# A change to a kernel

A Trainium2 kernel in Tile for eight cores. Each change is traced through the code before it is run; then its result is given, and at the end why.

## The inputs

From the reference program:

~~~python
kernel_name = 'mk_sandwich_d1_jaxref_r4_2e5e98'
~~~

The reference program's inputs, by name, type and shape, before any split over the cores:

~~~text
L0_attn_hidden: bfloat16 [8, 512, 256]
L0_attn_norm1_w: bfloat16 [256]
L0_attn_norm2_w: bfloat16 [256]
L0_attn_g_wq: bfloat16 [256, 256]
L0_attn_g_kv_down: bfloat16 [256, 64]
L0_attn_g_k_up: bfloat16 [64, 64]
L0_attn_g_v_up: bfloat16 [64, 64]
L0_attn_g_wo: bfloat16 [256, 256]
L0_attn_l_wq: bfloat16 [256, 256]
L0_attn_l_wk: bfloat16 [256, 64]
L0_attn_l_wv: bfloat16 [256, 64]
L0_attn_l_wo: bfloat16 [256, 256]
L0_ffn_gate_w: bfloat16 [256, 8]
L0_ffn_w1: bfloat16 [8, 256, 1024]
L0_ffn_w2: bfloat16 [8, 1024, 256]
L0_ffn_w3: bfloat16 [8, 256, 1024]
~~~

## The kernel

This version passes the check below. Parts that the changes do not touch are left out, as marked.

~~~python
from contextlib import ExitStack
import numpy as np
import ml_dtypes
from concourse import mybir
import concourse.bass as bass
from concourse.replica_groups import (
    PhysicalAddress,
    get_dma_mask_from_physical,
    logical_to_physical_core_id,
)
F = mybir.dt.float32
R = mybir.dt.float32r
B = mybir.dt.bfloat16
# ... lines 14 to 19 left out
def _consts():
# ... lines 21 to 29 left out
    tabs = np.zeros((128, 1024), np.float32)
    for li, base in enumerate((1e6, 1e4)):
        inv = (1.0 / np.float32(base) ** (np.arange(0, 16, 2, dtype=np.float32) / np.float32(16))).astype(np.float32)
# ... lines 33 to 38 left out
        tabs[:, 512 * li : 512 * li + 512] = np.tile(tab, (4, 1))
# ... lines 40 to 52 left out
    return f, sel, tabs, m.astype(ml_dtypes.bfloat16)
def kernel(tc, ins, outs):
    nc = tc.nc
    cf, cs_, ctb, cm = _consts()
    cf_d = nc.inline_tensor(cf, name="cst_f")
    csel_d = nc.inline_tensor(cs_, name="cst_s")
    ctab_d = nc.inline_tensor(ctb, name="cst_t")
    cm_d = nc.inline_tensor(cm, name="cst_m")
    I = {k[3:]: v for k, v in ins.items()}
    G, V, S, T = nc.gpsimd, nc.vector, nc.scalar, nc.tensor
    with ExitStack() as es:
        P = es.enter_context(tc.sbuf_pool(name="sb", bufs=1))
# ... lines 65 to 68 left out
        every = D.tile([NCH, 8, 128 * CW, 256], B, name="every", addr_space="Local")
        cc = es.enter_context(tc.collective(replica_groups=[list(range(8))], shared_outs=[every[:]], sems=NCH))
        x = P.tile([128, 4, 256], B, name="x")
        mk = P.tile([128, 1002], B, name="mk")
        w1 = P.tile([128, 8, 2, 1024], B, name="w1")
        w3 = P.tile([128, 8, 2, 1024], B, name="w3")
        w2 = P.tile([128, 8, 8, 256], B, name="w2")
        gw_b = P.tile([128, 2, 8], B, name="gw_b")
        bias = P.tile([128, 4], F, name="bias")
        tmp4 = P.tile([128, 4], F, name="tmp4")
        tmp4b = P.tile([128, 4], F, name="tmp4b")
        h = P.tile([128, 4, 256], F, name="h")
        xn = P.tile([128, 4, 256], F, name="xn")
        xsb = P.tile([128, 4, 256], B, name="xsb")
        posm = P.tile([128, 4, 8], F, name="posm")
        pg = P.tile([128, 2, 4, 8], B, name="pg")
        iop = P.tile([128, 2], F, name="iop")
        scr = D.tile([8, 2, 512], B, name="scr", addr_space="Local")
        yo = P.tile([128, 4, 256], B, name="yo")
        fl = P.tile([128, 8], F, name="fl")
        good = P.tile([128, 8], F, name="good")
        flag = P.tile([1, 1], mybir.dt.int32, name="flag")
        V.memset(bias[:, 0:1], 1e-5)
        V.memset(bias[:, 1:2], 1e-6)
        V.memset(bias[:, 2:3], -4.0)
        V.memset(bias[:, 3:4], 1e-11)
        V.memset(fl[:], 0.0)
        def attention(safe):
            with ExitStack() as ph:
                attention_body(safe, ph)
        def attention_body(safe, ph):
            sfx = "r" if safe else ""
            Q = ph.enter_context(tc.sbuf_pool(name="at" + sfx, bufs=1))
            Q2 = ph.enter_context(tc.sbuf_pool(name="at2" + sfx, bufs=2))
            PS = ph.enter_context(tc.psum_pool(name="ps" + sfx, bufs=1))
# ... lines 104 to 132 stand in the diff
                    nc.sync.dma_start(out=wo_b[32 * g : 32 * g + 32, li], in_=I[nm][64 * g : 64 * g + 64, :].rearrange("(pr r) n -> r pr n", r=32))
            nc.sync.dma_start(out=nw[:, 1, :], in_=I["attn_norm2_w"][:].rearrange("(k p) -> p k", p=128))
            nc.sync.dma_start(out=wq_b[:, 1], in_=I["attn_l_wq"][:, :].rearrange("(k p) n -> p k n", p=128))
            lkv_b = Q.tile([128, 2, 2, 64], B, name="lkv_b")
            nc.sync.dma_start(out=lkv_b[:, 0], in_=I["attn_l_wk"][:, :].rearrange("(k p) n -> p k n", p=128))
            nc.sync.dma_start(out=lkv_b[:, 1], in_=I["attn_l_wv"][:, :].rearrange("(k p) n -> p k n", p=128))
            if not safe:
                nc.sync.dma_start(out=gw_b[:], in_=I["ffn_gate_w"][:, :].rearrange("(k p) e -> p k e", p=128))
                for e in range(8):
# ... lines 142 to 173 stand in the diff
                dr = d[:, :, :, 1].rearrange("p a n (i two) -> p a n i two", two=2)
                sr = src.rearrange("p a n (i two) -> p a n i two", two=2)
                for w in range(2):
                    G.tensor_copy(dr[:, :, :, :, w], sr[:, :, :, :, 1 - w])
            def wq_build(li):
                rotcols(
                    wqc[:, li].rearrange("p t k (g c) -> p t (k g) c", g=4),
                    wq_b[:, li].rearrange("p k (g t d) -> p t (k g) d", g=4, t=4),
                )
# ... lines 183 to 215 stand in the diff
                am = Q.tile([128, 3, 128], F, name="am")
                G.memset(am[:], 0.0)
                for g in range(4):
                    G.memset(am[32 * g : 32 * g + 1, 1], 1.0)
                G.tensor_copy(onerow[:], am[:, 1])
                G.affine_select(out=am[:, 2], in_=am[:, 0], pattern=[[1, 128]], compare_op=ALU.is_ge, fill=-1e30, base=-65, channel_multiplier=-1)
                G.affine_select(out=am[:, 0], in_=am[:, 0], pattern=[[-1, 128]], compare_op=ALU.is_ge, fill=-1e30, base=0, channel_multiplier=1)
                G.affine_select(out=am[:, 1], in_=am[:, 0], pattern=[[1, 128]], compare_op=ALU.is_ge, fill=-1e30, base=63, channel_multiplier=-1)
            def row_maxima(li, qcr, t):
                cols = Q.tile([128, 4, 128], F, name="mxc", tag="mxc")
                V.memset(cols[:], 0.0)
                for i in range(4):
                    for g in range(4):
                        r = slice(32 * g, 32 * g + 32)
                        k0 = 0 if li == 0 else max(0, 128 * i - 128)
                        n = 128 * i + 128 - k0
                        ps = acc()
                        T.matmul(ps[:, 0:n], qcr[r, t, 128 * i : 128 * i + 128], qcr[r, 4, k0 : k0 + n], start=True, stop=True)
                        sm = Q2.tile([128, 512], F, name="sm", tag="sm", bufs=1)
                        if n > 128 and li == 0:
                            V.tensor_copy(sm[:, 0 : n - 128], ps[:, 0 : n - 128])
                        elif n > 128:
                            V.tensor_add(sm[:, 0:128], ps[:, 0:128], am[:, 2])
                        V.tensor_add(sm[:, n - 128 : n], ps[:, n - 128 : n], am[:, li])
                        V.tensor_reduce(out=cols[:, i, 32 * g : 32 * g + 1], in_=sm[:, 0:n], axis=AX.X, op=ALU.max)
                pt = acc()
                for i in range(4):
                    T.transpose(pt[:, 128 * i : 128 * i + 128], cols[:, i], ident)
                negmax = Q.tile([128, 512], R, name="negmax", tag="negmax")
# ... lines 245 to 262 stand in the diff
                kb = acc()
# ... lines 264 to 269 stand in the diff
                def square(t):
# ... lines 271 to 280 stand in the diff
                    rt = Q.tile([32, 512], F, name="rt" + nm)
                    rs = Q.tile([32, 512], R, name="rs" + nm)
                    S.activation(out=rt[:], in_=ss[0:32], func=ACT.Ln, bias=bias[0:32, 1:2])
                    S.activation(out=rs[:], in_=rt[:], func=ACT.Exp, scale=-0.5)
                    return rs
                def bcast(t, rs):
                    bc = acc()
                    T.matmul(bc[:], sel[0:20, t], rs[0:20], start=True, stop=True)
# ... lines 289 to 350 stand in the diff
                segs = ((0,), (1,), (2, 3)) if li == 0 else ((0, 1), (2, 3))
                NS = len(segs)
                nd = {}
                negmax = {}
                def score(t, si, blk, pt):
                    js = segs[si]
                    if safe and si == 0 and blk == 0:
                        negmax[t] = row_maxima(li, qcr, t)
                    sc = big()
                    o = 0
                    for j in js:
                        for b in range(2):
                            r = slice(64 * blk + 32 * b, 64 * blk + 32 * b + 32)
                            T.matmul(sc[:, b, o : o + wid[j]], qcr[r, 4, 128 * j : 128 * j + 128], qcr[r, t, 128 * j : 128 * j + wid[j]], start=True, stop=not safe)
                            if safe:
                                T.matmul(sc[:, b, o : o + wid[j]], onerow[r, :], negmax[t][r, 128 * j : 128 * j + wid[j]], start=False, stop=True)
                        o += wid[j]
                    S.activation(out=pt[:, 2 * blk : 2 * blk + 2, 0:o], in_=sc[:, :, 0:o], **EXP)
                def mask(si, pt):
                    js = segs[si]
                    if li == 0 and len(js) == 1:
                        pm, m = pt[:, :, 0:128], mk[:, 0:128].unsqueeze(1).to_broadcast([128, 4, 128])
                    elif li == 0:
                        pm = pt[:].rearrange("p g (u c) -> p g u c", u=2)[:, :, :, 0:128]
                        m = mk[:, 0:128].unsqueeze(1).unsqueeze(1).to_broadcast([128, 4, 2, 128])
                    elif si == 0:
                        pm = pt[:].rearrange("p g (u c) -> p g u c", u=2)
                        m = mk[:, 128:320].unsqueeze(1).unsqueeze(1).to_broadcast([128, 4, 2, 192])
                    else:
                        pm, m = pt[:, :, 0:320], mk[:, 128:448].unsqueeze(1).to_broadcast([128, 4, 320])
                    V.tensor_mul(pm, pm, m)
                def pv(t, si, pt, i):
                    pr, tt = t // 2, t % 2
                    if (tt, si, i) == (0, 0, 0):
                        nd[pr] = (ndt(), ndt())
                    lo = 16 if tt == 0 else 0
                    o = 0
                    for j in segs[si]:
                        q0, w = 128 * j, wid[j]
                        for g in range(4):
                            lhs = vp[:, li, j, g, lo : lo + 32] if i == 1 else onp[:, lo : lo + 32]
                            T.matmul(nd[pr][i][32 * g : 32 * g + 32, q0 : q0 + w], lhs, pt[:, g, o : o + w], start=(tt, j) == (0, 0), stop=(tt, j) == (1, 3), skip_group_check=True)
                        o += w
                lds = [Q2.tile([128, 512], F, name="ld", tag="ld", bufs=2) for _ in range(2)]
                def guard(pr):
                    if not safe:
                        V.tensor_reduce(out=fl[:, 2 * li + pr : 2 * li + pr + 1], in_=lds[pr][:], axis=AX.X, op=ALU.max, apply_absolute_value=True)
                def finish(pr, c0, c1):
                    den, num = nd[pr]
                    ld = lds[pr]
                    rec = Q2.tile([128, 512], F, name="rec", bufs=1)
                    S.activation(out=ld[:, c0:c1], in_=den[:, c0:c1], func=ACT.Ln)
                    S.activation(out=rec[:, c0:c1], in_=ld[:, c0:c1], func=ACT.Exp, scale=-1.0)
                    V.tensor_mul(at[:, pr, c0:c1], num[:, c0:c1], rec[:, c0:c1])
                LAG = 0 if safe else 2
                steps = [(t, si) for t in range(4) for si in range(NS)]
                pts = {}
                for n in range(len(steps) + LAG):
                    old = steps[n - LAG] if n >= LAG else None
                    if n < len(steps):
                        t, si = steps[n]
                        pt = pts[n] = Q2.tile([128, 4, 512 if li == 0 else 384], B, name="pt", tag="pt", bufs=2 if safe else 4)
                        score(t, si, 0, pt)
                    if old and not safe:
# ... lines 415 to 427 stand in the diff
                            pv(*old, pts[n - LAG], 0)
                        pv(*old, pts[n - LAG], 1)
# ... lines 430 to 475 stand in the diff
                gw = Q.tile([128, 2, 8], R, name="gw")
                G.tensor_copy(gw[:], gw_b[:])
# ... lines 478 to 487 stand in the diff
                    mv, r, n, tm = (lnw[k + which] for k in ("mv", "r", "n", "t"))
                    sl = slice(2 * half, 2 * half + 2)
                    G.tensor_scalar(n[:, sl], mv[:, sl, 0], -1.0, None, ALU.mult)
                    G.tensor_mul(n[:, sl], n[:, sl], r[:, sl])
                    for t in range(2 * half, 2 * half + 2):
                        S.activation(out=xm[:, t], in_=x[:, t], func=ACT.Identity, bias=lnw["n1"][:, t : t + 1])
                def residual_half(half):
                    for t in range(2 * half, 2 * half + 2):
                        V.scalar_tensor_tensor(h[:, t], h[:, t], lnw["r1"][:, t : t + 1], xm[:, t], ALU.mult, ALU.add)
                def norm_half(half):
                    for t in range(2 * half, 2 * half + 2):
                        V.tensor_scalar(xn[:, t], h[:, t], lnw["mv2"][:, t, 0:1], lnw["r2"][:, t : t + 1], ALU.subtract, ALU.mult)
                        G.tensor_copy(xsb[:, t], xn[:, t])
                def trans_half(half):
                    ps = acc()
                    for kt in range(2):
                        for t in range(2):
                            T.transpose(ps[:, 256 * kt + 128 * t : 256 * kt + 128 * t + 128], xn[:, 2 * half + t, 128 * kt : 128 * kt + 128], ident)
                    S.activation(out=xsT[:, half], in_=ps[:].rearrange("p (k c) -> p k c", k=2), func=ACT.Copy)
                def half_done(half):
# ... lines 508 to 514 stand in the diff
                stats_half(h, "2", 1)
                norm_half(0)
                trans_half(0)
                norm_half(1)
                trans_half(1)
                pl = acc()
                for t in range(4):
                    for kt in range(2):
                        T.matmul(pl[:, 8 * t : 8 * t + 8], xsT[:, t // 2, kt, 128 * (t % 2) : 128 * (t % 2) + 128], gw[:, kt], start=kt == 0, stop=kt == 1)
                mx = Q.tile([128, 4, 8], F, name="mx")
                mi = Q.tile([128, 4, 8], mybir.dt.uint32, name="mi")
                lg = Q.tile([128, 4, 8], F, name="lg")
                guard1(1)
                V.tensor_copy(lg[:], pl[:, 0:32].rearrange("p (t e) -> p t e", t=4))
                for t in range(4):
                    V.max(out=mx[:, t], in_=lg[:, t])
                for t in range(4):
                    V.max_index(out=mi[:, t], in_max=mx[:, t], in_values=lg[:, t])
                mif = Q.tile([128, 4, 2], F, name="mif")
                V.tensor_copy(mif[:], mi[:, :, 0:2])
                iota8 = mk[:, 992:1000].unsqueeze(1).to_broadcast([128, 4, 8])
                oh1 = Q.tile([128, 4, 8], F, name="oh1")
                oh2 = Q.tile([128, 4, 8], F, name="oh2")
                V.tensor_tensor(oh1[:], iota8, mif[:, :, 0:1].to_broadcast([128, 4, 8]), ALU.is_equal)
                V.tensor_tensor(oh2[:], iota8, mif[:, :, 1:2].to_broadcast([128, 4, 8]), ALU.is_equal)
                selb = Q.tile([128, 4, 8], B, name="selb")
                V.tensor_add(selb[:], oh1[:], oh2[:])
                pp = acc()
                T.matmul(pp[:, 0:32], mk[:, 448:576], selb[:].rearrange("p t e -> p (t e)"), start=True, stop=False, skip_group_check=True)
                for u in range(3):
                    T.matmul(pp[:, 8 * u + 8 : 32].rearrange("p (t e) -> p t e", e=8), mk[:, 576:704], selb[:, u : u + 1].to_broadcast([128, 3 - u, 8]), start=False, stop=u == 2, skip_group_check=True)
                dl = Q.tile([128, 4, 1], F, name="dl")
                V.tensor_sub(dl[:], mx[:, :, 1:2], mx[:, :, 0:1])
                S.activation(out=dl[:], in_=dl[:], func=ACT.Exp)
                V.scalar_tensor_tensor(posm[:], pp[:, 0:32].rearrange("p (t e) -> p t e", t=4), 1.0, selb[:], ALU.add, ALU.mult)
                g1 = Q.tile([128, 4, 1], F, name="g1")
                G.tensor_scalar(g1[:], dl[:], 1.0, None, ALU.add)
                V.reciprocal(g1[:], g1[:])
                G.tensor_mul(dl[:], dl[:], g1[:])
                G.tensor_mul(oh1[:], oh1[:], g1[:].to_broadcast([128, 4, 8]))
                G.tensor_mul(oh2[:], oh2[:], dl[:].to_broadcast([128, 4, 8]))
                G.tensor_add(pg[:, 1], oh1[:], oh2[:])
        def rsq(out, in_, beps, tmp, scale=1.0):
            S.activation(out=tmp, in_=in_, func=ACT.Ln, bias=beps, scale=scale)
            S.activation(out=out, in_=tmp, func=ACT.Exp, scale=-0.5)
        def raise_flag(W2, PA):
# ... lines 561 to 563 left out
            one = W2.tile([128, 1], F, name="one", bufs=1)
            V.memset(one[:], 1.0)
            ps = PA.tile([128, 257], F, name="yp", tag="m", bufs=2)
            T.matmul(ps[0:1, 0:5], one[:], good[:, 0:5], start=True, stop=True)
            fs = W2.tile([1, 1], F, name="fs", bufs=1)
            V.tensor_reduce(out=fs[:], in_=ps[0:1, 0:5], axis=AX.X, op=ALU.add)
            V.tensor_copy(flag[:], fs[:])
        def experts(safe):
            with ExitStack() as xs:
                experts_body(safe, xs)
        def experts_body(safe, xs):
            sfx = "r" if safe else ""
            W2 = xs.enter_context(tc.sbuf_pool(name="wk" + sfx, bufs=2, reuse_waits="tile"))
            PA = xs.enter_context(tc.psum_pool(name="pa" + sfx, bufs=1))
            oacc = [PA.tile([128, 2, 256], F, name="oacc%d" % i) for i in range(2)]
            CAP = 160
            ib = mk[:, 704:832]
            def combine(ct, yb, first, last):
                for t in range(4):
                    T.matmul(oacc[t // 2][:, t % 2], ct[:, 128 * t : 128 * t + 128], yb[:], start=first and t % 2 == 0, stop=last, skip_group_check=True)
            def window():
                xgs, hts, cts = {}, {}, {}
                rows = W2.tile([128, 8, 2, 512], B, name="rows", bufs=1)
                rowq = W2.tile([128, 2, 2, 512], B, name="rowq", bufs=1)
                def gather(e):
                    oh = W2.tile([128, 4, CAP], B, name="oh", tag="oh", bufs=3)
# ... lines 590 to 592 left out
                    for kt in range(2):
                        for t in range(4):
                            T.matmul(xg[:, kt], xsb[:, t, 128 * kt : 128 * kt + 128], oh[:, t], start=t == 0, stop=t == 3)
                    xgs[e] = W2.tile([128, 2, CAP], B, name="xgb", tag="xgb", bufs=3)
                    S.activation(out=xgs[e][:], in_=xg[:], func=ACT.Copy)
                def spread():
                    G.tensor_copy(pg[:, 0], posm[:])
                    tp = PA.tile([64, 128], B, name="tp", tag="m", bufs=2)
                    T.transpose(tp[:], pg[:].rearrange("p w t e -> p (w t e)"), ib)
                    tps = W2.tile([64, 128], B, name="tps", bufs=1)
                    S.activation(out=tps[:], in_=tp[:], func=ACT.Copy)
                    for w in range(2):
                        nc.sync.dma_start(out=scr[:, w].rearrange("e (t c) -> t e c", t=4), in_=tps[32 * w : 32 * w + 32, :])
                    for e0, e1 in ((0, 1), (1, 4)):
                        nc.sync.dma_start(out=rows[:, e0:e1], in_=scr[e0:e1].rearrange("(a e) w c -> a e w c", a=1).to_broadcast([128, e1 - e0, 2, 512]))
                    for k in range(4):
                        nc.sync.dma_start(
                            out=rowq[32 * k : 32 * k + 32].rearrange("p q w c -> p q (w c)"),
                            in_=scr[:].rearrange("(a q k) w c -> k a q (w c)", a=1, k=4)[k].to_broadcast([32, 2, 1024]),
                        )
                    nc.sync.dma_start(out=rows[:, 4:8], in_=scr[4:8].rearrange("(a e) w c -> a e w c", a=1).to_broadcast([128, 4, 2, 512]))
                def up(e):
                    hT = hts[e] = W2.tile([128, 8, CAP], B, name="hT", tag="hT", bufs=8)
                    for f0 in (0, 3, 6):
                        nf = min(3, 8 - f0)
                        pa = PA.tile([128, 3, CAP], F, name="pa", tag="pa", bufs=2)
                        pb = PA.tile([128, 3, CAP], F, name="pb", tag="pb", bufs=2)
                        for dst, w in ((pa, w1), (pb, w3)):
                            for f in range(nf):
                                for kt in range(2):
                                    c0 = 128 * (f0 + f)
                                    T.matmul(dst[:, f], w[:, e, kt, c0 : c0 + 128], xgs[e][:, kt], start=kt == 0, stop=kt == 1)
                        sa = W2.tile([128, 3, CAP], B, name="sa")
                        S.activation(out=sa[:, 0:nf], in_=pa[:, 0:nf], func=ACT.Silu)
                        V.tensor_mul(hT[:, f0 : f0 + nf], sa[:, 0:nf], pb[:, 0:nf])
                def gated(row, col):
                    ct = W2.tile([128, 512], B, name="ct", tag="ct", bufs=3)
                    V.scalar_tensor_tensor(ct[:], row[:, 0], iop[:, col : col + 1], row[:, 1], ALU.is_equal, ALU.mult)
                    return ct
                def down(e):
                    ct = gated(rows[:, e], 0)
                    yp = PA.tile([128, 256], F, name="yp", tag="m", bufs=2)
                    for f in range(8):
                        T.matmul(yp[:], hts[e][:, f, 0:128], w2[:, e, f], start=f == 0, stop=f == 7)
                    yb = W2.tile([128, 256], B, name="yb")
                    S.activation(out=yb[:], in_=yp[:], func=ACT.Copy)
                    return ct, yb
                def down_rest(q):
                    ct = gated(rowq[:, q], 1)
                    yp = PA.tile([128, 256], F, name="yp", tag="m", bufs=2)
                    for f in range(8):
                        for k in range(4):
                            T.matmul(yp[32 * k : 32 * k + 32, :], hts[4 * q + k][:, f, 128:160], w2[:, 4 * q + k, f], start=f == 0, stop=f == 7, skip_group_check=True)
                    yb = W2.tile([128, 256], B, name="yb")
                    S.activation(out=yb[:], in_=yp[:], func=ACT.Copy)
# ... lines 648 to 653 left out
                for e in range(8):
# ... lines 655 to 658 left out
                    if e == 6:
                        tc.keep_in_program_order(S.preload_act_table_set("natural_log_exp_and_others"))
                    if todo:
                        combine(*todo.pop(0), e == 1 and not safe, False)
                    todo.append(down(e))
                    if e == 2 and not safe:
                        raise_flag(W2, PA)
                    if e in (4, 7):
                        todo.append(down_rest(e // 5))
                while todo:
                    a = todo.pop(0)
                    combine(*a, False, not todo and not safe)
            tc.keep_in_program_order(S.preload_act_table_set("silu_and_others"))
            if not safe:
                with tc.manual_schedule(engines={mybir.EngineType.PE}):
                    window()
            else:
                zt = W2.tile([128, 512], B, name="zt", bufs=1)
                V.memset(zt[:], 0.0)
                for i in range(2):
                    T.matmul(oacc[i][:].rearrange("p t d -> p (t d)"), zt[:, 0:128], zt[:], start=True, stop=False, skip_group_check=True)
# ... lines 680 to 685 left out
            for c in range(2):
                sl = slice(2 * c, 2 * c + 2)
                for t in range(2 * c, 2 * c + 2):
                    st = W2.tile([128, V.BN_STATS_DIM], F, name="bnst")
# ... lines 690 to 693 left out
            for c in range(2):
                sl = slice(2 * c, 2 * c + 2)
# ... lines 696 to 705 left out
        for arm in tc.SwitchCoreId([mybir.EngineType.Pool]):
            r = arm.logical % 8
            node = arm.pa.node_id
            dst = logical_to_physical_core_id(arm.logical - r, node)
            pa = PhysicalAddress.from_phys(dst, node_id=node)
# ... lines 711 to 733 left out
~~~

## The check

Each version is built for the chip and then run in the instruction-level simulator with its race detector on. The run must end, and the outputs must be finite and agree with the reference within bounds. A version can fail by a data race, a semaphore race, a deadlock, NaN or inf, wrong values, a read of memory that it has not written, or a refusal by the build. The simulator fills memory that was never written with NaN and refuses most reads of bytes that still belong to an earlier tile. Tile gives a tile its slot at its first write; tiles of one tag take their slots in the order in which the code first writes them, while other ready work may be reordered; a deadlock over slots is found when the kernel is built.

## Change 1, to the kernel above

~~~diff
--- before.py
+++ after.py
@@ -104,29 +104,36 @@
             big = lambda: PS.tile([128, 2, 512], F, name="big", tag="big", bufs=2)
             acc = lambda: PS.tile([128, 512], F, name="acc", tag="acc", bufs=2)
             ndt = lambda: PS.tile([128, 512], F, name="nd", tag="nd", bufs=2)
+            wm = Q.tile([128, 128], B, name="wm")
+            V.memset(wm[:], 0.5)
+            identF = Q.tile([128, 128], F, name="identF")
+            ib0 = Q.tile([128, 128], B, name="ib0")
+            G.memset(identF[:], 0.0)
+            G.affine_select(out=identF[:], in_=identF[:], pattern=[[-1, 128]], compare_op=ALU.not_equal, fill=1.0, base=0, channel_multiplier=1)
+            G.tensor_copy(ib0[:], identF[:])
             S.preload_act_table_set("natural_log_exp_and_others")
             xv = I["attn_hidden"][0].rearrange("(t p) d -> p t d", p=128)
             if not safe:
                 nc.sync.dma_start(out=x[:, 0:2], in_=xv[:, 0:2])
                 S.dma_start(out=x[:, 2:4], in_=xv[:, 2:4])
-            wq_b = Q.tile([128, 2, 2, 256], B, name="wq_b")
-            nc.sync.dma_start(out=wq_b[:, 0], in_=I["attn_g_wq"][:, :].rearrange("(k p) n -> p k n", p=128))
-            cs = Q.tile([128, 512], R, name="cs")
-            G.dma_start(out=cs[:], in_=cf_d[:, :])
             kvd_b = Q.tile([128, 2, 64], B, name="kvd_b")
             nc.sync.dma_start(out=kvd_b[:], in_=I["attn_g_kv_down"][:, :].rearrange("(k p) n -> p k n", p=128))
-            nw = Q.tile([128, 2, 2], B, name="nw")
-            nc.sync.dma_start(out=nw[:, 0, :], in_=I["attn_norm1_w"][:].rearrange("(k p) -> p k", p=128))
+            wq_b = Q.tile([128, 2, 2, 256], B, name="wq_b")
+            S.dma_start(out=wq_b[:, 0], in_=I["attn_g_wq"][:, :].rearrange("(k p) n -> p k n", p=128))
             up_b = Q.tile([64, 2, 64], B, name="up_b")
             nc.sync.dma_start(out=up_b[:, 0, :], in_=I["attn_g_k_up"][:, :])
             nc.sync.dma_start(out=up_b[:, 1, :], in_=I["attn_g_v_up"][:, :])
+            nw = Q.tile([128, 2, 2], B, name="nw")
+            nc.sync.dma_start(out=nw[:, 0, :], in_=I["attn_norm1_w"][:].rearrange("(k p) -> p k", p=128))
+            cs = Q.tile([128, 384], R, name="cs")
+            G.dma_start(out=cs[:], in_=cf_d[:, 128:512])
             tabs = Q.tile([128, 2, 512], F, name="tabs")
             S.dma_start(out=tabs[:, 0], in_=ctab_d[:, 0:512])
             sel = Q.tile([32, 5, 128], R, name="sel")
             G.dma_start(out=sel[:], in_=csel_d[:, :].rearrange("p (t c) -> p t c", t=5))
             if not safe:
                 S.dma_start(out=mk[:], in_=cm_d[:, :])
-            S.dma_start(out=tabs[:, 1], in_=ctab_d[:, 512:1024])
+            nc.sync.dma_start(out=tabs[:, 1], in_=ctab_d[:, 512:1024])
             wo_b = Q.tile([128, 2, 2, 256], B, name="wo_b")
             for li, nm in enumerate(("attn_g_wo", "attn_l_wo")):
                 for g in range(4):
@@ -142,32 +149,28 @@
                     nc.sync.dma_start(out=w1[:, e], in_=I["ffn_w1"][e].rearrange("(k p) f -> p k f", p=128))
                     nc.sync.dma_start(out=w3[:, e], in_=I["ffn_w3"][e].rearrange("(k p) f -> p k f", p=128))
                     nc.sync.dma_start(out=w2[:, e], in_=I["ffn_w2"][e].rearrange("(k p) d -> p k d", p=128))
-            wm = Q.tile([128, 128], B, name="wm")
-            V.memset(wm[:], 0.5)
+            ident = identF[:]
+            zsum = cs[:, 0:256]
+            psm = cs[:, 256:384]
+            nwf = Q.tile([128, 2, 2], F, name="nwf")
+            wqc = Q.tile([128, 2, 4, 2, 128], R, name="wqc")
+            kupv = Q.tile([64, 256], R, name="kupv")
+            kvdT = Q.tile([64, 256], R, name="kvdT")
+            wkv = Q.tile([128, 2, 256], R, name="wkv")
+            wkc = Q.tile([128, 2, 128], R, name="wkc")
+            wv = Q.tile([128, 2, 64], R, name="wv")
+            wo = Q.tile([128, 2, 2, 256], R, name="wo")
+            vp = Q.tile([128, 2, 4, 4, 48], B, name="vp")
+            onp = Q.tile([128, 48], B, name="onp")
+            V.memset(vp[:], 0.0)
+            V.memset(onp[:], 0.0)
+            V.memset(onp[:, 16:32], 1.0)
+            G.tensor_copy(kupv[:, 192:256], vp[0:64, 0, 0, 0:2, 0:32])
             def warm(n):
                 if not safe:
                     ps = acc()
                     for _ in range(n):
                         T.matmul(ps[:], wm[:], wm[:].unsqueeze(1).to_broadcast([128, 4, 128]), start=True, stop=True)
-            ident = cs[:, 0:128].bitcast(F)
-            zsum = cs[:, 128:384]
-            psm = cs[:, 384:512]
-            nwf = Q.tile([128, 2, 2], F, name="nwf")
-            wqc = Q.tile([128, 2, 4, 2, 128], R, name="wqc")
-            kvd = Q.tile([128, 2, 128], R, name="kvd")
-            kupc = Q.tile([64, 128], R, name="kupc")
-            vup = Q.tile([64, 64], R, name="vup")
-            wkc = Q.tile([128, 2, 128], R, name="wkc")
-            wv = Q.tile([128, 2, 64], R, name="wv")
-            wo = Q.tile([128, 2, 2, 256], R, name="wo")
-            zz = Q.tile([128, 2, 64], F, name="zz")
-            vp = Q.tile([128, 2, 4, 4, 48], B, name="vp")
-            onp = Q.tile([128, 48], B, name="onp")
-            G.memset(zz[:], 0.0)
-            G.memset(vp[:], 0.0)
-            G.memset(onp[:], 0.0)
-            G.memset(onp[:, 16:32], 1.0)
-            G.tensor_copy(kvd[:, :, 64:128], zz[:])
             def rotcols(dst, src):
                 d = dst.rearrange("p a n (h c) -> p a n h c", h=2)
                 G.tensor_copy(d[:, :, :, 0], src)
@@ -183,33 +186,37 @@
             def v4(ap):
                 return ap.rearrange("p (a g c) -> p a g c", a=1, g=4)
             epsI = Q.tile([128, 128], R, name="epsI")
-            G.tensor_scalar(epsI[:], cs[:, 0:128].bitcast(F), 1e-6, None, ALU.mult)
+            G.tensor_scalar(epsI[:], identF[:], 1e-6, None, ALU.mult)
+            rotcols(v4(kupv[:, 0:128]), v4(up_b[:, 0]))
+            G.tensor_copy(kupv[:, 128:192], up_b[:, 1])
+            G.tensor_copy(nwf[:, 0], nw[:, 0])
             wq_build(0)
-            G.tensor_copy(kvd[:, :, 0:64], kvd_b[:])
-            G.tensor_copy(nwf[:, 0], nw[:, 0])
-            rotcols(v4(kupc[:]), v4(up_b[:, 0]))
-            G.tensor_copy(vup[:], up_b[:, 1])
-            G.tensor_copy(wo[:, 0], wo_b[:, 0])
-            def ln_stats(src, nm):
-                mv = Q.tile([128, 4, 2], F, name=nm + "_mv")
-                for t in range(4):
-                    st = Q2.tile([128, V.BN_STATS_DIM], F, name="bnst")
-                    V.bn_stats(out=st[:], in_=src[:, t, :])
-                    V.bn_aggr(out=mv[:, t, :], in_=st[:])
-                return mv
-            mv = ln_stats(x, "ln0")
+            mv = Q.tile([128, 4, 2], F, name="ln0_mv")
+            nm = Q.tile([128, 4], F, name="nm")
             eb = Q.tile([128, 4], F, name="eb")
             ebr = Q.tile([128, 4, 128], R, name="ebr")
             rv = Q.tile([128, 4], F, name="rv")
             rstd = Q.tile([128, 4], F, name="rstd0")
-            for t in range(4):
-                V.tensor_scalar(xn[:, t], x[:, t], mv[:, t, 0:1], None, ALU.subtract)
+            def pair_stats(out, ins):
+                sts = [Q2.tile([128, V.BN_STATS_DIM], F, name="bnst%d" % i, tag="bnst%d" % i) for i in range(len(ins))]
+                for st, a in zip(sts, ins):
+                    V.bn_stats(out=st[:], in_=a)
+                for st, o in zip(sts, out):
+                    V.bn_aggr(out=o, in_=st[:])
+            for half in range(2):
+                ts = (2 * half, 2 * half + 1)
+                pair_stats([mv[:, t, :] for t in ts], [x[:, t, :] for t in ts])
+                V.tensor_scalar(nm[:, ts[0] : ts[1] + 1], mv[:, ts[0] : ts[1] + 1, 0], -1.0, None, ALU.mult)
+                V.tensor_scalar(xn[:, ts[0]], x[:, ts[0]], mv[:, ts[0], 0:1], None, ALU.subtract)
+                S.activation(out=xn[:, ts[1]], in_=x[:, ts[1]], func=ACT.Identity, bias=nm[:, ts[1] : ts[1] + 1])
             G.tensor_scalar(eb[:], mv[:, :, 1], 1.0 + 1e-6, 1e-11, ALU.mult, ALU.add)
             G.tensor_copy(ebr[:], eb[:].unsqueeze(2).to_broadcast([128, 4, 128]))
-            rsq(rv[:], mv[:, :, 1], bias[:, 3:4], tmp4b[:], 1.0 + 1e-6)
-            rsq(rstd[:], mv[:, :, 1], bias[:, 0:1], tmp4[:])
-            for t in range(4):
-                G.tensor_scalar(h[:, t], xn[:, t], rstd[:, t : t + 1], None, ALU.mult)
+            G.tensor_copy(wo[:, 0], wo_b[:, 0])
+            def late_setup():
+                rsq(rv[:], mv[:, :, 1], bias[:, 3:4], tmp4b[:], 1.0 + 1e-6)
+                rsq(rstd[:], mv[:, :, 1], bias[:, 0:1], tmp4[:])
+                for t in range(4):
+                    G.tensor_scalar(h[:, t], xn[:, t], rstd[:, t : t + 1], None, ALU.mult)
             onerow = am = None
             if safe:
                 onerow = Q.tile([128, 128], R, name="onerow")
@@ -245,18 +252,32 @@
                 V.tensor_scalar(negmax[:], pt[:], -1.0, None, ALU.mult)
                 return negmax
             EXP = dict(func=ACT.Exp, bias=0.0 if safe else bias[:, 2:3], scale=0.25)
-            def layer(li, src, h, after_xt=None, done=None):
-                xt = Q.tile([128, 2, 512], R, name="xt", tag="xt")
-                if li == 0:
-                    warm(11)
-                pst = [acc(), acc()]
-                for t in range(4):
-                    for kt in range(2):
-                        T.transpose(pst[kt][:, 128 * t : 128 * t + 128], src[:, t, 128 * kt : 128 * kt + 128], ident)
-                S.activation(out=xt[:, 0], in_=pst[0][:], func=ACT.Copy, scale=nwf[:, li, 0:1])
-                if after_xt:
-                    after_xt()
-                V.tensor_scalar(xt[:, 1], pst[1][:], nwf[:, li, 1:2], None, ALU.mult)
+            def fold_kv():
+                pk = acc()
+                for kt in range(2):
+                    T.matmul(pk[0:64, 128 * kt : 128 * kt + 128], kvd_b[:, kt], ib0[:], start=True, stop=True)
+                S.activation(out=kvdT[:], in_=pk[0:64, 0:256], func=ACT.Copy)
+                return acc
+            def fold_kv2():
+                pw = acc()
+                for kt in range(2):
+                    T.matmul(pw[:, 256 * kt : 256 * kt + 256], kvdT[:, 128 * kt : 128 * kt + 128], kupv[:], start=True, stop=True)
+                S.activation(out=wkv[:].rearrange("p k c -> p (k c)"), in_=pw[:], func=ACT.Copy)
+            def xt_half(li, xt, src, half):
+                one = li == 1 and half == 0
+                pa = acc() if half == 0 else ndt()
+                pb = pa if one else acc() if half == 0 else ndt()
+                ob = 256 if one else 0
+                for t2 in range(2):
+                    for kt, (p, o) in enumerate(((pa, 0), (pb, ob))):
+                        T.transpose(p[:, o + 128 * t2 : o + 128 * t2 + 128], src[:, 2 * half + t2, 128 * kt : 128 * kt + 128], ident)
+                c = slice(256 * half, 256 * half + 256)
+                S.activation(out=xt[:, 0, c], in_=pa[:, 0:256], func=ACT.Copy, scale=nwf[:, li, 0:1])
+                if one:
+                    S.activation(out=xt[:, 1, c], in_=pb[:, ob : ob + 256], func=ACT.Copy, scale=nwf[:, li, 1:2])
+                else:
+                    V.tensor_scalar(xt[:, 1, c], pb[:, 0:256], nwf[:, li, 1:2], None, ALU.mult)
+            def layer(li, xt, h, tail):
                 tab = tabs[:, li]
                 qcr = Q.tile([128, 5, 512], R, name="qc", tag="qc")
                 qc = qcr[:].bitcast(F)
@@ -264,6 +285,7 @@
                 misc = big()
                 q23 = big()
                 qb = [ndt()[:], ndt()[:], q23[:, 0], q23[:, 1]]
+                wk_, wv_ = (wkv[:, :, 0:128], wkv[:, :, 128:192]) if li == 0 else (wkc[:], wv[:])
                 def qproj(t):
                     for kt in range(2):
                         T.matmul(qb[t], wqc[:, li, t, kt], xt[:, kt], start=kt == 0, stop=kt == 1)
@@ -271,10 +293,10 @@
                     sq = Q2.tile([128, 512], R, name="sq", tag="sq", bufs=3)
                     S.activation(out=sq[:], in_=kb[:] if t == 4 else qb[t], func=ACT.Square)
                     return sq
-                def meansq(dst, t, sq, first, last):
-                    if first:
-                        for u in range(4):
-                            T.matmul(dst[:, 128 * u : 128 * u + 128], ebr[:, u], epsI[:], start=u == 0, stop=False, skip_group_check=True)
+                def epssq(dst):
+                    for u in range(4):
+                        T.matmul(dst[:, 128 * u : 128 * u + 128], ebr[:, u], epsI[:], start=u == 0, stop=False, skip_group_check=True)
+                def meansq(dst, t, sq, last):
                     off = 128 - 4 * t
                     T.matmul(dst, zsum[:, off : off + 128], sq[:], start=False, stop=last, skip_group_check=True)
                 def rsqrt_rows(ss, nm):
@@ -289,62 +311,52 @@
                     return bc
                 def rope(t):
                     V.tensor_mul(qcr[:, t], qb[t], tab)
-                psl = latT = None
-                if li == 0:
-                    psl = acc()
-                    for kt in range(2):
-                        T.matmul(psl[:], kvd[:, kt], xt[:, kt], start=kt == 0, stop=kt == 1)
-                    latT = Q.tile([64, 512], R, name="latT")
-                    S.activation(out=latT[:], in_=psl[0:64], func=ACT.Copy)
-                    qproj(0)
-                    T.matmul(kb[:], kupc[:], latT[:], start=True, stop=True)
-                else:
-                    for kt in range(2):
-                        T.matmul(kb[:], wkc[:, kt], xt[:, kt], start=kt == 0, stop=kt == 1)
-                    qproj(0)
+                for kt in range(2):
+                    T.matmul(kb[:], wk_[:, kt], xt[:, kt], start=kt == 0, stop=kt == 1)
+                qproj(0)
                 qproj(1)
                 kc = Q2.tile([128, 512], R, name="kc", bufs=1)
-                sq0 = [(0, square(0))]
+                sq4 = square(4)
                 V.tensor_mul(kc[:], kb[:], tab)
-                sq0.append((4, square(4)))
+                sq0 = square(0)
                 rope(0)
-                sq0.append((1, square(1)))
+                ssa, psv = misc[:, 0], misc[:, 1]
+                epssq(ssa)
+                meansq(ssa, 4, sq4, False)
+                meansq(ssa, 0, sq0, True)
                 kr = acc()
                 T.matmul(kr[:], psm, kc[:], start=True, stop=True)
+                rsa = rsqrt_rows(ssa, "a")
+                V.tensor_copy(qcr[:, 4], kr[:])
                 qproj(2)
-                ssa = misc[:, 0]
-                for n, (t, sq) in enumerate(sq0):
-                    meansq(ssa, t, sq, n == 0, n == 2)
-                rsa = rsqrt_rows(ssa, "a")
-                if li == 1:
-                    guard0(1)
+                qproj(3)
+                sq2 = [(1, square(1))]
+                rope(1)
+                for t in range(4):
+                    for kt in range(2):
+                        T.matmul(psv[:, 64 * t : 64 * t + 64], xt[:, kt, 128 * t : 128 * t + 128], wv_[:, kt], start=kt == 0, stop=kt == 1)
+                if li == 0:
+                    late_setup()
+                else:
                     rsq(rv[:], ss1[:], bias[:, 1:2], tmp4[:])
-                V.tensor_copy(qcr[:, 4], kr[:])
-                qproj(3)
-                sq2 = [(2, square(2)), (3, square(3))]
-                psv = misc[:, 1]
-                for t in range(4):
-                    if li == 0:
-                        T.matmul(psv[:, 64 * t : 64 * t + 64], latT[:, 128 * t : 128 * t + 128], vup[:], start=True, stop=True)
-                    else:
-                        for kt in range(2):
-                            T.matmul(psv[:, 64 * t : 64 * t + 64], xt[:, kt, 128 * t : 128 * t + 128], wv[:, kt], start=kt == 0, stop=kt == 1)
+                sq2 += [(2, square(2)), (3, square(3))]
+                bcs = [bcast(t, rsa) for t in (4, 0)]
+                V.tensor_mul(qcr[:, 4, 0:256], qc[:, 4, 0:256], bcs[0][:, 0:256])
+                V.tensor_mul(qcr[:, 0], qc[:, 0], bcs[1][:])
+                V.tensor_mul(qcr[:, 4, 256:512], qc[:, 4, 256:512], bcs[0][:, 256:512])
                 V.tensor_tensor(vp[:, li, :, :, 16:32], psv[:, 0:256].rearrange("p (t g d) -> p t g d", t=4, g=4), rv[:].unsqueeze(2).unsqueeze(3).to_broadcast([128, 4, 4, 16]), ALU.mult)
-                for t in (4, 0):
-                    bc = bcast(t, rsa)
-                    V.tensor_mul(qcr[:, t], qc[:, t], bc[:])
-                rope(1)
                 rope(2)
                 rope(3)
                 ssb = None
                 rsb = None
                 if safe:
                     ssb = acc()
-                    for m_, (t_, sq) in enumerate(sq2):
-                        meansq(ssb[:], t_, sq, m_ == 0, m_ == 1)
+                    epssq(ssb[:])
+                    for t_, sq in sq2:
+                        meansq(ssb[:], t_, sq, t_ == 3)
                     rsb = rsqrt_rows(ssb, "b")
                     for t in (1, 2, 3):
-                        bc = bcast(t, rsa if t == 1 else rsb)
+                        bc = bcast(t, rsb)
                         V.tensor_mul(qcr[:, t], qc[:, t], bc[:])
                 at = Q.tile([128, 2, 512], R, name="at", tag="at")
                 wid = (512, 384, 256, 128) if li == 0 else (192, 192, 192, 128)
@@ -415,13 +427,14 @@
                         pv(*old, pts[n - LAG], 0)
                     if n == 0 and not safe:
                         ssb = acc()
-                        for m_, (t_, sq) in enumerate(sq2):
-                            meansq(ssb[:], t_, sq, m_ == 0, m_ == 1)
+                        epssq(ssb[:])
+                        for t_, sq in sq2:
+                            meansq(ssb[:], t_, sq, t_ == 3)
                     if n < len(steps):
                         score(t, si, 1, pt)
                         mask(si, pt)
-                    if n == 0 and not safe:
-                        bc = bcast(1, rsa)
+                    if n == 1 and not safe:
+                        bc = bcast(1, rsb)
                         V.tensor_mul(qcr[:, 1], qc[:, 1], bc[:])
                     if old:
                         if safe:
@@ -430,46 +443,60 @@
                         if old == (1, NS - 1):
                             finish(0, 0, 512)
                             guard(0)
+                        if old == (3, NS - 2):
+                            finish(1, 0, 256)
                     if n == 0 and not safe:
                         rsb = rsqrt_rows(ssb, "b")
-                    warm(1 + li)
                     if n < len(steps) and t in (1, 2) and si == 0 and not safe:
                         bc = bcast(t + 1, rsb)
                         V.tensor_mul(qcr[:, t + 1], qc[:, t + 1], bc[:])
-                pos = []
-                for half in range(2):
-                    finish(1, 256 * half, 256 * half + 256)
+                def project(half):
                     po = acc()
-                    if half == 0:
-                        for _ in range(0 if safe else 4):
-                            T.matmul(po[:], wm[:], wm[:].unsqueeze(1).to_broadcast([128, 4, 128]), start=True, stop=True, skip_group_check=True)
-                    pos.append(po)
                     for t2 in range(2):
                         t = 2 * half + t2
                         for pr in range(2):
                             T.matmul(po[:, 256 * t2 : 256 * t2 + 256], at[:, pr, 128 * t : 128 * t + 128], wo[:, li, pr], start=pr == 0, stop=pr == 1)
-                for half in range(2):
-                    V.tensor_add(h[:, 2 * half : 2 * half + 2], h[:, 2 * half : 2 * half + 2], pos[half][:].rearrange("p (t d) -> p t d", t=2))
-                    if done:
-                        done(half)
+                    sl = slice(2 * half, 2 * half + 2)
+                    V.tensor_add(h[:, sl], h[:, sl], po[:].rearrange("p (t d) -> p t d", t=2))
+                project(0)
+                finish(1, 256, 512)
+                tail(0)
+                if li == 0:
+                    guard(1)
+                project(1)
+                tail(1)
                 return guard
             ENG = {mybir.EngineType.PE, mybir.EngineType.Activation, mybir.EngineType.DVE}
             with tc.manual_schedule(engines=ENG):
-                guard0 = layer(0, xn, h)
+                warm(8)
+                xt0 = Q.tile([128, 2, 512], R, name="xt", tag="xt")
+                fold_kv()
+                xt_half(0, xt0, xn, 0)
+                fold_kv2()
+                xt_half(0, xt0, xn, 1)
+                nxt = {}
+                ss1 = Q.tile([128, 4], F, name="ss1")
+                sqj = Q.tile([128, 256], B, name="sqj")
+                eb1 = Q.tile([128, 4], F, name="eb1")
+                def to_layer1(half):
+                    if half == 0:
+                        nxt["xt"] = Q.tile([128, 2, 512], R, name="xt", tag="xt")
+                    xt_half(1, nxt["xt"], h, half)
+                    sl = slice(2 * half, 2 * half + 2)
+                    for t in range(2 * half, 2 * half + 2):
+                        if half == 0:
+                            S.activation(out=sqj[:], in_=h[:, t], func=ACT.Square, scale=1.0 / 16.0, accum_out=ss1[:, t : t + 1])
+                        else:
+                            V.scalar_tensor_tensor(sqj[:], h[:, t], 1.0 / 256.0, h[:, t], ALU.mult, ALU.mult, accum_out=ss1[:, t : t + 1])
+                    G.tensor_scalar(eb1[:, sl], ss1[:, sl], 1e-6, None, ALU.add)
+                    G.tensor_copy(ebr[:, sl], eb1[:, sl].unsqueeze(2).to_broadcast([128, 2, 128]))
+                G.tensor_copy(nwf[:, 1], nw[:, 1])
+                layer(0, xt0, h, to_layer1)
                 wq_build(1)
                 for kt in range(2):
                     rotcols(v4(wkc[:, kt]), v4(lkv_b[:, 0, kt]))
                 G.tensor_copy(wv[:], lkv_b[:, 1])
-                G.tensor_copy(nwf[:, 1], nw[:, 1])
                 G.tensor_copy(wo[:, 1], wo_b[:, 1])
-                ss1 = Q.tile([128, 4], F, name="ss1")
-                sqj = Q.tile([128, 256], B, name="sqj")
-                eb1 = Q.tile([128, 4], F, name="eb1")
-                def stats():
-                    for t in range(4):
-                        V.scalar_tensor_tensor(sqj[:], h[:, t], 1.0 / 256.0, h[:, t], ALU.mult, ALU.mult, accum_out=ss1[:, t : t + 1])
-                    G.tensor_scalar(eb1[:], ss1[:], 1e-6, None, ALU.add)
-                    G.tensor_copy(ebr[:], eb1[:].unsqueeze(2).to_broadcast([128, 4, 128]))
                 lnw = {k: Q.tile([128, 4, 2] if k[:2] == "mv" else [128, 4], F, name="ln" + k) for k in ("mv1", "mv2", "r1", "r2", "n1", "n2", "t1", "t2")}
                 xm = Q.tile([128, 4, 256], F, name="xm", tag="qc")
                 xsT = Q.tile([128, 2, 2, 256], R, name="xsT", tag="xt")
@@ -478,10 +505,8 @@
                 def stats_half(src, which, half):
                     mv, r, n, tm = (lnw[k + which] for k in ("mv", "r", "n", "t"))
                     sl = slice(2 * half, 2 * half + 2)
-                    for t in range(2 * half, 2 * half + 2):
-                        st = Q2.tile([128, V.BN_STATS_DIM], F, name="bnst")
-                        V.bn_stats(out=st[:], in_=src[:, t, :])
-                        V.bn_aggr(out=mv[:, t, :], in_=st[:])
+                    ts = (2 * half, 2 * half + 1)
+                    pair_stats([mv[:, t, :] for t in ts], [src[:, t, :] for t in ts])
                     S.activation(out=tm[:, sl], in_=mv[:, sl, 1], func=ACT.Ln, bias=bias[:, 0:1])
                     S.activation(out=r[:, sl], in_=tm[:, sl], func=ACT.Exp, scale=-0.5)
                 def shift_half(which, half):
@@ -508,7 +533,7 @@
                     stats_half(h, "1", half)
                     shift_half("1", half)
                 G.tensor_copy(iop[:], mk[:, 1000:1002])
-                guard1 = layer(1, h, h, stats, done=half_done)
+                guard1 = layer(1, nxt["xt"], h, half_done)
                 residual_half(0)
                 stats_half(h, "2", 0)
                 residual_half(1)
~~~

### Trace

1. Hunks in order.
   - Setup: `wm` moves up. `identF` and `ib0` are new. DMAs change order and queue, and `cs` shrinks from 512 to 384 columns.
   - Constants: `kvd`, `kupc`, `vup`, `zz` go. `kupv`, `kvdT`, `wkv` come. The `vp` and `onp` memsets move to V.
   - Statistics: `pair_stats` uses tags `bnst0` and `bnst1`. `late_setup` defers `rv`, `rstd`, `h`.
   - Layer head: `fold_kv`, `fold_kv2`, `xt_half` on tags `acc` and `nd`.
   - Projections: `latT` goes and `epssq` is split out. `ssa` now holds t = 4, 0 and `ssb` holds t = 1, 2, 3.
   - Loop: `bcast(1, rsb)` at n == 1, an early `finish(1, 0, 256)`, no warm matmuls.
   - Tail: `project`, `tail`, `to_layer1`. `ss1` is partly summed on ScalarE.

2. Constant offsets. `cf_d[:, 128:512]` drops the first 128 columns, so old 128:384 becomes 0:256 (`zsum`) and old 384:512 becomes 256:384 (`psm`). Both match the new slices. The lost identity is rebuilt: `identF` is zeroed, then `not_equal` on partition minus column fills 1.0 on the diagonal. `ident = identF[:]` is fp32, like `xn`, `h` and `cols`. The R destination is still loaded from `G`, the queue that may cast.

3. Folded weights. `T.matmul(pk[0:64, ...], kvd_b[:, kt], ib0[:])` has a 128x64 stationary and a 128x128 moving operand, giving 64x128, the transpose of kv_down. `fold_kv2` multiplies 64x128 by 64x256 into 128x256 per kt, filling 512 fp32 columns, one bank. `kupv` is written at 0:128 by `rotcols`, at 128:192 from `up_b[:, 1]`, and at 192:256 with zeros, so no unwritten column is read. `wk_` and `wv_` take 0:128 and 128:192, both used with `[:, kt]`. The algebra is (x·down)·up = x·(down·up).

4. Is `G.tensor_copy(kupv[:, 192:256], vp[0:64, 0, 0, 0:2, 0:32])` legal? The output is [64, 64] and the input [64, 2, 32]: 64 elements per partition on both sides, SBUF to SBUF, start partition 0. The element order does not matter because `V.memset(vp[:], 0.0)` precedes it. Whether the builder insists on equal ranks is not shown, and the Trainium skill does not say. This stays a residual risk.

5. Space, in bytes per partition, small tiles rounded to 32.
   - Persistent: the three weights 98304, x 2048, mk 2016, h and xn 8192, xsb and yo 4096, posm and pg 256, eight small tiles 256. Sum 115168.
   - Attention, wm through onp: 35488. epsI, statistics and ebr: 2848. That makes 38336.
   - qc 10240, sq 6144, rt/rs 8192, kc 2048, at 4096, ld 4096, rec 2048, pt 16384, xt 4096 bring 95680. The rest (ss1, sqj, eb1, lnw, router tiles) adds 1696: 97376.
   - Total 212544. The SBUF page of the Trainium skill gives 224 KiB less a 16 KiB carveout, about 208 KiB, so a few hundred are left.
   - Against the old code, 4928 removed and 5024 added is +96. In safe mode `pt` loses 8192 while `am`, `onerow`, `mxc`, `sm`, `negmax` add 8192. It fits, narrowly.

6. `acc` slots (2), in order of first write: warm a1, pk a2, then pa a3 and pb a4, pw a5, kb a6, kr a7, bcasts a8 and a9. Then a10 is ssb, a11 is bc1, a12 and a13 are the later bcasts, a14 is po0, a15 is the layer-1 transpose, a16 is po1.
   - a4 waits for the ACT copy into `kvdT`, emitted earlier. a7 waits for the `wkv` copy. a8 waits for `square(4)` and `kc`.
   - a10 waits for the multiply by `bcs[1]`, which stands before the loop. a15 waits for the multiply of `qcr[:, 3]`. a16 waits for the first add into `h`.
   Each release stands earlier in program order, so there is no cycle.

7. `nd` and `big` slots. `xt_half(0, ..., 1)` takes n1, n2. `qb[0:2]` are n3, n4, then pr = 0 takes n5, n6 and pr = 1 takes n7, n8. `to_layer1(1)` takes n9, n10 after `finish(1, 256, 512)` has read n7 and n8, since `tail(1)` follows it. `misc` is first written by `epssq` and `q23` by `qproj(2)`. The first two score tiles reuse them after the `vp` multiply and `rope(3)`, both before the loop. No hang appears here either.

8. Sum-of-squares groups. `epssq` sets start only at u == 0, clearing the bank, and the other three fill clear columns. `meansq` then adds. `ssa` ends with t = 0. `ssb` receives 1, 2, 3 and stops at `t_ == 3`. Rows absent from either hold only the positive eps term, so Ln stays finite. `psv` lies in the other bank of `misc`. The sq tag has 3 slots: `square(2)` replaces sq4 and `square(3)` replaces sq0, both consumed by `ssa` before.

9. Is `qcr[:, 1]` normalised before use? `rsb` is built at the end of n == 0 and `bcast(1, rsb)` runs at n == 1. The first t = 1 score is n = 3 in layer 0 (NS = 3) and n = 2 in layer 1 (NS = 2). Both come later. In safe mode all three use `rsb` before the loop.

10. Are columns 0:256 final at `old == (3, NS - 2)`? In layer 0, j = 0 covers from 0, j = 1 from 128, and the pending j = 2, 3 from 256. In layer 1, j = 0 covers 0:192 and j = 1 covers 128:320, with j = 2, 3 again from 256. So they are final. Later PE writes hit the same banks that ACT and DVE read, and Tile's bank dependencies serialise that. The PSUM page of the Trainium skill allows a synchronised read inside a group.

11. Tail. `project(0)` reads `at` columns 0:256 of both pr, written by `finish(0, 0, 512)` and the early finish. `guard(1)` comes after both halves of `lds[1]`. Layer 1 calls `guard1(1)` later. Layer 0's `h` comes from `late_setup` before the add.

12. Layer-1 inputs. The new `xt` takes its slot after layer 0's last matmul on `xt0`. Half 0 packs kt at 0 and 256 of one bank, both read by ACT. Half 1 uses two tiles. `nwf[:, 1]` is now copied before `layer(0, ...)`, whose tail reads it. `ss1` on ACT sums (h/16)^2, equal to h^2/256. Both halves of `ss1`, `eb1` and `ebr` are written before layer 1 reads them. `xm` and `xsT` reuse `qc` and `xt` after layer 1's scores and projections.

13. Weighing. No failing order or value was found. The riskiest new access is the mid-group read by `finish(1, 0, 256)`, closed by `q0, w = 128 * j, wid[j]` for data and by the tile's bank tracking for order. What remains is the rank mismatch in step 4 and the few hundred bytes left in step 5, both build matters. The forecast is a pass.

Verdict before the run: it passes the check (chance of passing: 81 in 100).

### Result

The version passed the check.

## Why change 1 passed

A near version read memory that it had not written, or went out of bounds:

~~~text
concourse.bass_interp.WorkerFailure: Worker process crashed during simulation: 1 (exit code 1), 2 (exit code 1), 3 (exit code 1), 4 (exit code 1), 5 (exit code 1), 6 (exit code 1), 7 (exit code 1), 8 (exit code 1)
Worker 1 raised RuntimeError: Attempt to read data for sbuf tensor nwf_207 (id: 37) accessed memory that's uninitialized
(The other workers' errors are in this exception's `raised`, and on stderr.)
~~~

From that version to this one:

~~~diff
--- before.py
+++ after.py
@@ -491,4 +491,5 @@
                     G.tensor_scalar(eb1[:, sl], ss1[:, sl], 1e-6, None, ALU.add)
                     G.tensor_copy(ebr[:, sl], eb1[:, sl].unsqueeze(2).to_broadcast([128, 2, 128]))
+                G.tensor_copy(nwf[:, 1], nw[:, 1])
                 layer(0, xt0, h, to_layer1)
                 wq_build(1)
@@ -496,5 +497,4 @@
                     rotcols(v4(wkc[:, kt]), v4(lkv_b[:, 0, kt]))
                 G.tensor_copy(wv[:], lkv_b[:, 1])
-                G.tensor_copy(nwf[:, 1], nw[:, 1])
                 G.tensor_copy(wo[:, 1], wo_b[:, 1])
                 lnw = {k: Q.tile([128, 4, 2] if k[:2] == "mv" else [128, 4], F, name="ln" + k) for k in ("mv1", "mv2", "r1", "r2", "n1", "n2", "t1", "t2")}
~~~

The easiest place to break was layer 1's input scaling. The change hands `to_layer1` to `layer(0, xt0, h, to_layer1)`, and its calls `tail(0)` and `tail(1)` run `xt_half(1, nxt["xt"], h, half)` inside layer 0. That reads `nwf[:, li, 0:1]` and `nwf[:, li, 1:2]` with li = 1. The only writer of those bytes is `G.tensor_copy(nwf[:, 1], nw[:, 1])`, and here it stands just before the layer 0 call; `nw[:, 1, :]` is filled by an earlier DMA.

The near version differs only in having that copy after the call, so the tail's reads were traced ahead of the write. Tile orders accesses by the order in which the code makes them, so nothing could make the read wait. Its message, "sbuf tensor nwf_207 ... accessed memory that's uninitialized", names the tile. It does not name the instruction; likely the first `S.activation` of `tail(0)`, scaled by `nwf[:, li, 0:1]`.

In the kernel before the change the copy also followed layer 0, but the scaling stood at the head of `layer(1, h, h, stats, done=half_done)`, after the copy.

The deciding rule, that a read needs an earlier write in code order, comes from the code and the message.

On a chip. No chip run of this version is shown, and a pass in the simulator leaves that open.

The trace in hindsight. Step 12 decided it: "`nwf[:, 1]` is now copied before `layer(0, ...)`, whose tail reads it" is the line the near version lacks. Step 13 ranked the mid-group read by `finish(1, 0, 256)` as riskiest and left `nwf` out. Recounted: 115168 + 38336 + 57344 + 1696 = 212544 bytes, a few hundred under about 208 KiB; +96 from 4928 removed and 5024 added. The pass settles two open doubts: the builder took `G.tensor_copy(kupv[:, 192:256], ...)` with its unequal ranks, and the space was enough. Two steps lean on left-out lines: step 5 assumes that lines 65 to 68 add no SBUF tile, and the row claim of step 8 assumes the contents of `zsum`, which the printed lines do not show; the cause above does not.

To carry over. When a change moves the next layer's input preparation into the previous layer's tail, check that each per-layer constant it reads is written, in code order, before the call that now contains the read.
